# A change to a kernel

A Trainium2 kernel in raw Bass. Each change is traced through the code before it is run; then its result is given, and at the end why.

## The inputs

The reference program's inputs, by name, type and shape:

~~~text
x: float32 [16, 256, 256]
ctx_1024: float32 [16, 256, 256]
g_xattn: float32 [1]
g_ffn: float32 [1]
L0_xattn_w_q: float32 [256, 256]
L0_xattn_b_q: float32 [256]
L0_xattn_w_k: float32 [256, 256]
L0_xattn_b_k: float32 [256]
L0_xattn_w_v: float32 [256, 256]
L0_xattn_b_v: float32 [256]
L0_xattn_w_o: float32 [256, 256]
L0_xattn_b_o: float32 [256]
L0_ffn_conf_w: float32 [8, 256]
L0_ffn_conf_b: float32 [8]
L0_ffn_gate_w: float32 [8, 1024, 256]
L0_ffn_up_w: float32 [8, 1024, 256]
L0_ffn_down_w: float32 [8, 256, 1024]
L0_ffn_wealth: float32 [8]
~~~

## The kernel

This version passes the check below. Parts that the changes do not touch are left out, as marked.

~~~python
import concourse.bass as bass
from concourse import mybir
from contextlib import ExitStack
BATCHES, SEQ, D = 16, 256, 256
HEADS, DK = 16, 16
EXPERTS, INNER = 8, 1024
P = 128
TOKENS = BATCHES * SEQ
HC = D // P
QT = SEQ // P
SLOT = 32
GROUPS = HEADS * SLOT // P
HPG = P // SLOT
STACK = 64
HPP = P // STACK
HPAIRS = HEADS // HPP
SHIFT = 3 * DK
TILE = 256
TT = TILE // P
FIRST = P
REGION = TOKENS + TILE
STAGES = 3
EARLY = 2
KNOWN = 13
ROW = 272
COMB = D
TOKCOL = D + EXPERTS
NFIRST, NCONST = 6, 13
BLOCKS = P // DK // HPP
MISC = 3
IC = INNER // P
PAIRS = IC // 2
WCOLS = 3 * HC * INNER
EPS = 1e-5
FAR = -3.0e38
fp32 = mybir.dt.float32
f32r = mybir.dt.float32r
i32 = mybir.dt.int32
ALU = mybir.AluOpType
ACT = mybir.ActivationFunctionType
AX = mybir.AxisListType
def build_program(nc, x, ctxT, wq, wk, wv, wo, bq, bk, bv, bo, confT, conf_b, wealth, g_attn, g_ffn,
                  gate_T, up_T, down_T, ident, tri, expert_row, expert_no, token_no, ones_at, pick_rows, pad_rows, out):
    disp = nc.dram_tensor("dispatched", [EXPERTS * REGION, ROW], fp32, kind="Internal").ap()
    with ExitStack() as keep:
        def sb(stack, name, shape, dt=fp32):
            return stack.enter_context(nc.sbuf_tensor(name, shape, dt))
        def sem(name):
            return keep.enter_context(nc.semaphore(name))
        stage = [sb(keep, f"stage{i}", [P, WCOLS]) for i in range(EARLY)]
        idn = sb(keep, "idn", [P, P])
        pads = sb(keep, "pads", [P, ROW])
        counts = sb(keep, "counts", [P, EXPERTS], i32)
        tiles = sb(keep, "tiles", [P, EXPERTS], i32)
        early_weight = sb(keep, "early_weight", [P, 16])
        early_token = sb(keep, "early_token", [P, 16], i32)
        s_stage = [[sem(f"stage{b}_loaded{n}") for n in range(3)] for b in range(STAGES)]
        s_split = [sem(f"weights_split{n}") for n in range(3)]
        s_hi = sem("weights_hi")
        s_padded = [sem("low_experts_padded"), sem("high_experts_padded")]
        third = WCOLS // 3
        def load_third(eng, e, n, to):
            of = (gate_T, up_T, down_T)[n][e % EXPERTS]
            eng.dma_start(to[:, n * third:(n + 1) * third], of).then_inc(s_stage[e % STAGES][n], 16)
# ... lines 65 to 71 stand in the diff
        def _(sp):
            experts[0](sp, *attention[0](sp))
        @block.tensor
        def _(pe):
            experts[1](pe, *attention[1](pe))
        @block.scalar
        def _(act):
            experts[2](act, *attention[2](act))
        @block.vector
        def _(dve):
# ... lines 82 to 88 stand in the diff
    def wait_ge(self, semaphore, value):
        if not isinstance(value, int):
            self.eng.reg_mov(self.register, value)
            value = self.register
        self.eng.wait_ge(*self.seen)
        self.eng.wait_ge(semaphore, value)
def attention_stage(nc, sb_in, sem, load_third, stage, disp, out, x, ctxT, wq, wk, wv, wo,
                    bq, bk, bv, bo, confT, conf_b, wealth, g_attn, g_ffn, ident, tri,
                    expert_row, expert_no, token_no, ones_at, pick_rows, pad_rows, idn, pads, s_padded, counts, tiles):
    with ExitStack() as own:
        def sb(name, shape, dt=fp32):
            return sb_in(own, name, shape, dt)
        cT = [sb(f"ctxT{i}", [P, HC, SEQ]) for i in range(2)]
        wq_s = sb("wq_s", [P, HC, D])
        wk_s = sb("wk_s", [P, HC, D])
        wv_s = sb("wv_s", [P, HC, D])
        xn = sb("xn", [P, QT, D])
        xT = sb("xT", [P, HC, SEQ])
        dense = {what: sb(f"{what}_dense", [P, HC, SEQ]) for what in "QK"}
        x_all = sb("x_all", [P, BATCHES, QT, D])
        high = {what: sb(f"{what}_high", [P, HC, SEQ], f32r) for what in "QK"}
        rest = {what: sb(f"{what}_rest", [P, HC, SEQ], f32r) for what in "QK"}
        picks = {what: sb(f"picks_{what}", [P, QT, P], f32r) for what in ("Q high", "Q rest", "K high", "K rest")}
        q = [sb(f"queries{i}", [P, HPAIRS, SEQ], f32r) for i in range(2)]
        k = [sb(f"keys{i}", [P, HPAIRS, SEQ], f32r) for i in range(2)]
        probs = [sb(f"probs{i}", [P, HPG, QT, SEQ]) for i in range(2)]
        wo_s = sb("wo_s", [P, HC, D])
        bq_s = sb("bq_s", [P, HC])
        bk_s = sb("bk_s", [P, HC])
        bv_s = sb("bv_s", [P, D])
        bo_s = sb("bo_s", [P, D])
        conf_s = sb("conf_s", [P, HC, EXPERTS])
        cb_s = sb("cb_s", [P, QT, EXPERTS])
        wealth_s = sb("wealth_s", [P, QT, EXPERTS])
        eoff = sb("eoff", [P, QT, EXPERTS])
        eno = sb("eno", [P, QT, EXPERTS])
        tok = sb("tok", [P, BATCHES * QT], i32)
        tri_s = sb("tri_s", [P, P])
        before = sb("before", [P, P], f32r)
# ... lines 128 to 172 left out
        scores = own.enter_context(nc.psum_tensor("scores", [P, HPP * QT, SEQ], fp32))
# ... lines 174 to 176 left out
        names = """x_loaded x_rest_loaded ctx_loaded consts_loaded pads_loaded pads_stored consts_made constants_ready
            misc_written ln_stats ln_chain ln_scaled ln_done ln2_chain ln2_stats ln2_scaled
            ln2_done bias_added q_split k_split high_chain unit_written unit_read first_loaded picks_loaded picks_ready half_made shifted max_scored max_taken pv_done pv_read
            sums_inverted first_rows_padded extra_known x2_stored sigmoid_half_ready route_chain masks_ready second_ready
            rows_chain rows_ready scattered count_chain counted values_made
            scale_chain scale2_chain""".split()
        s = {n: sem(n) for n in names}
        misc_read = [sem(f"misc_read{n}") for n in range(MISC)]
# ... lines 185 to 187 left out
        class Use:
# ... lines 189 to 198 left out
            def free(self, eng, what):
                n, uses = self.place(what)
                if not (isinstance(uses, int) and uses == 0):
# ... lines 202 to 209 left out
        def units_before(b):
            last = isinstance(b, int) and b == BATCHES - 1
            return b * len(UNITS) + (2 * len(STACKS) if not last else len(STACKS))
        def unit(b, what):
            order = [n for n in UNITS if n not in STACKS] if isinstance(b, int) and b >= BATCHES - 2 else UNITS
            return units_before(b) + order.index(what)
        def is_last(b):
            return isinstance(b, int) and b == BATCHES - 1
        def has_two_homes(b):
            return is_last(b)
# ... lines 220 to 238 left out
        ITER14 = Use(without(AHEAD), after_all(full_use(BATCHES - 3)))
# ... lines 240 to 242 left out
        def over_batches(eng, body):
            body(0, 0, ITER0, True, True, False, False)
            body(1, 1, ITER1, True, True, True, False)
            with eng.Fori(1, BATCHES // 2 - 1) as i:
                for b, par in ((i * 2, 0), (i * 2 + 1, 1)):
                    body(b, par, full_use(b), True, True, True, True)
            body(BATCHES - 2, 0, ITER14, False, True, True, True)
            body(BATCHES - 1, 1, ITER15, False, False, True, True)
        def of_batch(b, t):
            return x_all[:, bass.ds(b, 1), t, :].rearrange("p o d -> p (o d)")
        def is_first(b):
            return isinstance(b, int) and b == 0
# ... lines 255 to 263 left out
        def attention_over(eng):
            eng.wait_ge(s["counted"], 1)
            eng.wait_ge(s["second_ready"], BATCHES)
            eng.wait_ge(s["scattered"], BATCHES * 16 * 2 * QT)
            eng.wait_ge(s["x2_stored"], 16 * BATCHES)
        def pad_experts(eng, experts):
            eng.wait_ge(s["pads_loaded"], 16)
            eng.wait_ge(s["counted"], 1)
            for e in experts:
                n = eng.value_load(counts[0:1, e:e + 1], min_val=0, max_val=TOKENS)
                eng.dma_start(disp[bass.ds(n + e * REGION, TILE)].rearrange("(t p) d -> p t d", p=P),
                              pads[:].unsqueeze(1).to_broadcast([P, TT, ROW])).then_inc(s_padded[2 * e // EXPERTS], 16)
        def sync_attention(sp):
            def load_x(b, loaded="x_loaded"):
                sp.dma_start(x_all[:, b], x[b].rearrange("(t p) d -> p t d", p=P)).then_inc(s[loaded], 16)
            def load(of_all, name):
                for to, of in of_all:
                    sp.dma_start(to, of).then_inc(s[name], 16)
            def load_ctx(b, par):
                if not is_first(b):
                    sp.wait_ge(s["ctx_loaded"], b * 16)
                sp.dma_start(cT[par][:], ctxT[bass.ds(b, 1)].rearrange("o (c p) s -> p (o c) s", p=P)).then_inc(s["ctx_loaded"], 16)
            load_x(0)
            first = ((idn[:], ident), (wk_s[:], wk.rearrange("(c p) n -> p c n", p=P)), (bk_s[:], bk),
                     (wq_s[:], wq.rearrange("(c p) n -> p c n", p=P)), (bq_s[:], bq), (ones_row[:], ones_at))
            assert len(first) == NFIRST
            load(first[:1], "first_loaded")
            load_ctx(0, 0)
            load(first[1:], "first_loaded")
            load(((probs[0][:, :, 0, :], pick_rows),), "picks_loaded")
            load_ctx(1, 1)
            sp.wait_ge(s["x_loaded"], 16)
            load_x(1)
            consts = ((wv_s[:], wv.rearrange("(c p) n -> p c n", p=P)), (bv_s[:], bv),
                      (gates[:, 0:1], g_attn), (gates[:, 1:2], g_ffn), (bo_s[:], bo),
                      (wo_s[:], wo.rearrange("(c p) n -> p c n", p=P)),
                      (conf_s[:], confT.rearrange("(c p) n -> p c n", p=P)), (cb_s[:], conf_b),
                      (wealth_s[:], wealth), (eoff[:], expert_row), (eno[:], expert_no),
                      (tri_s[:], tri), (tok[:], token_no))
            assert len(consts) == NCONST
            load(consts, "consts_loaded")
            load(((pads[:], pad_rows),), "pads_loaded")
            def store_shift(b, par, use):
                use.read(sp, "MT")
                for u in range(HPP):
                    row_ = u * STACK + SHIFT
                    sp.dma_start(q[par][row_:row_ + 1].bitcast(fp32), max_rows[u * HPAIRS:(u + 1) * HPAIRS].bitcast(fp32)).then_inc(s["shifted"], 16)
            for b in range(2, BATCHES):
                load_x(b, "x_rest_loaded")
            store_shift(0, 0, PRO1)
            sp.wait_ge(s["pads_loaded"], 16)
            sp.dma_start(out[TOKENS:], pads[:, 0:D]).then_inc(s["pads_stored"], 16)
            for e in range(EARLY):
                sp.dma_start(disp[e * REGION:e * REGION + FIRST], pads[:]).then_inc(s["first_rows_padded"], 16)
            def store_residual(b, use):
                use.read(sp, "WO")
                sp.dma_start(out[bass.ds(b * SEQ, SEQ)].rearrange("(t p) d -> p t d", p=P),
                             x_all[:, bass.ds(b, 1)].rearrange("p o t d -> p (o t) d")).then_inc(s["x2_stored"], 16)
            def body(b, par, use, ahead, nxt, back, late):
# ... lines 323 to 328 stand in the diff
                    store_shift(b + 1, 1 - par, use)
            over_batches(sp, body)
            sp.wait_ge(s["scattered"], KNOWN * 16 * 2 * QT)
            return (lambda: store_residual(BATCHES - 1, EPILOGUE), lambda: pad_experts(sp, range(EXPERTS // 2)))
        def tensor_attention(pe):
            mm = nc.tensor.matmul
            def turn(source, what, use):
                use.free(pe, what)
                for t in range(QT):
                    for c in range(HC):
                        last = nc.tensor.transpose(use.bank(what)[:, c, t * P:(t + 1) * P], source[:, t, c * P:(c + 1) * P], idn[:])
                last.then_inc(s["misc_written"], 1)
            def turn_x(b, use):
                pe.wait_ge(s["ln_done"], b * QT + QT)
                turn(xn, "TX", use)
            def project(weights, source, what, use):
                use.free(pe, what)
                for o in range(HC):
                    for c in range(HC):
                        last = mm(use.bank(what)[:, o, :], weights[:, c, o * P:(o + 1) * P], source[:, c, :], start=c == 0, stop=c == HC - 1)
                last.then_inc(s["misc_written"], 1)
            def project_q(use):
                use.read(pe, "TX")
                project(wq_s, xT, "Q", use)
            def project_k(b, par, use):
                pe.wait_ge(s["ctx_loaded"], b * 16 + 16)
                project(wk_s, cT[par], "K", use)
            def project_v(par, use):
                use.free(pe, "V")
                for t in range(QT):
                    for c in range(HC):
                        last = mm(use.bank("V")[:, t, :], cT[par][:, c, t * P:(t + 1) * P], wv_s[:, c, :], start=c == 0, stop=c == HC - 1)
                last.then_inc(s["misc_written"], 1)
            def write_unit(n):
                if not (isinstance(n, int) and n == 0):
                    pe.wait_ge(s["unit_read"], n)
            def stack(b, what, c, n):
# ... lines 366 to 368 left out
                for i in range(QT):
                    for part, source in (("high", high), ("rest", rest)):
                        for half in range(HPP):
# ... lines 372 to 375 left out
            def max_scores(b, par, pair, units):
# ... lines 377 to 380 left out
                for t in range(QT):
                    for u in range(HPP):
# ... lines 383 to 385 left out
            def turn_maxima(b, use):
                pe.wait_ge(s["max_taken"], b * HPAIRS + HPAIRS)
                use.free(pe, "MT")
                for t in range(QT):
                    last = nc.tensor.transpose(use.bank("MT")[0:HEADS, 0, t * P:(t + 1) * P], max_neg[:, t, :], idn[:])
                last.then_inc(s["misc_written"], 1)
            def score(b, par, pair):
                if pair == 0:
                    pe.wait_ge(s["shifted"], b * (16 * HPP) + 16 * HPP)
                if has_two_homes(b) and pair > 0:
                    if pair == 1:
                        pe.wait_ge(s["max_taken"], BATCHES * HPAIRS)
# ... lines 398 to 401 left out
                for t in range(QT):
                    for u in range(HPP):
# ... lines 404 to 416 left out
            def turn_heads(b, t, use):
# ... lines 418 to 420 left out
                for g in range(GROUPS):
                    last = nc.tensor.transpose(use.bank(f"TO{t}")[:, g // 2, (g % 2) * P:(g % 2 + 1) * P], oS[:, g, t * P:(t + 1) * P], idn[:])
# ... lines 423 to 456 left out
            pe.wait_ge(s["first_loaded"], 16 * NFIRST)
# ... lines 458 to 478 left out
            def body(b, par, use, ahead, nxt, back, late):
# ... lines 480 to 488 left out
                if is_last(b):
# ... lines 490 to 512 left out
                if is_last(b):
# ... lines 514 to 537 left out
            last_batch = BATCHES - 1
# ... lines 539 to 544 left out
            def count_rows():
                pe.wait_ge(s["rows_ready"], BATCHES)
# ... lines 547 to 552 left out
        def scalar_attention(act):
            def exps(b, pair):
# ... lines 555 to 558 left out
                at = pair % 2 * HPP
                nc.scalar.activation(probs[g % 2][:, at:at + HPP].rearrange("p u t s -> p (u t) s"), home(b, pair),
# ... lines 561 to 571 left out
            def norm_x2(b, par):
                act.wait_ge(s["ln2_scaled"], b + 1)
                if not (isinstance(b, int) and b < 2):
# ... lines 575 to 606 left out
            act.wait_ge(s["first_loaded"], 16 * NFIRST)
# ... lines 608 to 658 left out
            def out_of_last():
                read_whole(oT[:], "TN", EPILOGUE)
                second_weight(BATCHES - 2)
            over_batches(act, body)
            return (out_of_last, lambda: norm_x2(BATCHES - 1, (BATCHES - 1) % 2), lambda: read_whole(x2T[:], "TX2", EPILOGUE),
                    lambda: sigmoid(EPILOGUE), lambda: second_weight(BATCHES - 1))
        def vector_attention(dve):
            V = nc.vector
            alone = Alone(dve, "dve_awaited", (s["x_loaded"], 16))
# ... lines 668 to 670 left out
            def stats_x(b):
                if isinstance(b, int) and b < 2:
                    dve.wait_ge(s["x_loaded"], b * 16 + 16)
                else:
                    dve.wait_ge(s["x_rest_loaded"], 16 * (BATCHES - 2))
                if not is_first(b):
                    alone.wait_ge(s["ln_stats"], b)
                link = chain(alone, "ln_chain", QT, b)
                for t in range(QT):
                    link(V.bn_stats(stats[:, t, :], of_batch(b, t)))
                if not is_first(b):
                    alone.wait_ge(s["ln_done"], b * QT)
# ... lines 683 to 692 left out
            def residual(b, use):
# ... lines 694 to 700 left out
                use.read(alone, "WO")
                link = chain(alone, "ln2_chain", QT, b)
# ... lines 703 to 713 left out
            def maxima(b, pair):
                dve.wait_ge(s["max_scored"], b * HPAIRS + (pair + 1))
                to = max_neg[:].rearrange("p t (u n) -> p u t n", u=HPP)[:, :, :, pair]
                V.tensor_reduce(to, maxps[:], AX.X, ALU.max, negate=True).then_inc(s["max_taken"], 1)
            def read_maxima(b, use):
                use.written(dve, "MT")
                if not is_first(b):
                    dve.wait_ge(s["shifted"], b * (16 * HPP))
# ... lines 722 to 810 left out
            def body(b, par, use, ahead, nxt, back, late):
# ... lines 812 to 814 left out
                if is_last(b):
# ... lines 816 to 826 left out
                max_of_next(2)
                if late:
                    first_choice(b - 2)
                max_of_next(3)
                if late:
                    second_choice(b - 2)
                if back:
                    residual(b - 1, use)
                max_of_next(4)
                if late:
                    positions(b - 2, par, use)
                max_of_next(5)
                max_of_next(6)
                max_of_next(7)
                if nxt:
                    read_maxima(b + 1, use)
                if back:
                    read_logits(b - 1, use)
            b = BATCHES - 1
            def out_of_last():
                norm_heads(b, 0, EPILOGUE)
                norm_heads(b, 1, EPILOGUE)
                first_choice(b - 1)
                second_choice(b - 1)
                residual(b, EPILOGUE)
                positions(b - 1, 1 - b % 2, EPILOGUE)
            def route_last():
                read_logits(b, EPILOGUE)
                first_choice(b)
                second_choice(b)
                positions(b, b % 2, EPILOGUE2)
            def count():
                EPILOGUE2.written(dve, "COUNT")
                link = chain(dve, "count_chain", 2, 0)
                link(V.tensor_copy(counts[:], EPILOGUE2.bank("COUNT")[:, 0, 0:EXPERTS]))
                link(V.tensor_scalar(tiles[:], EPILOGUE2.bank("COUNT")[:, 0, 0:EXPERTS], float(TILE - 1 - FIRST), None, ALU.add))
# ... lines 863 to 869 stand in the diff
                alone.wait_ge(s[stats_ready], b + 1)
                link = chain(alone, name, 3, b)
                link(G.tensor_scalar(rstd_[:], mv_[:, :, 1], EPS, None, ALU.add))
                link(G.tensor_tensor(rstd_[:], rstd_[:], minus_half[:], ALU.pow))
                link(G.tensor_tensor(shift_[:], mv_[:, :, 0], rstd_[:], ALU.mult))
                G.tensor_scalar(shift_[:], shift_[:], -1.0, None, ALU.mult).then_inc(s[done], 1)
            def scale_x(b):
                scale_of(b, "scale_chain", "ln_stats", mv, rstd, shift, "ln_scaled")
            def add_bias(b):
                pool.wait_ge(s["ln_done"], b * QT + QT)
                xb = x_all[:, bass.ds(b, 1)].rearrange("p o t d -> p (o t) d")
                G.tensor_tensor(xb, xb, bo_s[:].unsqueeze(1).to_broadcast([P, QT, D]), ALU.add).then_inc(s["bias_added"], 1)
            def split(b, what, use, units):
                use.read(alone, what)
                if not is_first(b):
                    alone.wait_ge(s["unit_written"], units)
                G.tensor_copy(high[what][:], dense[what][:]).then_inc(s["high_chain"], 1)
                alone.wait_ge(s["high_chain"], b * 2 + (1 if what == "K" else 2))
                G.tensor_tensor(rest[what][:], dense[what][:], high[what][:].bitcast(fp32),
                                ALU.subtract).then_inc(s["q_split" if what == "Q" else "k_split"], 1)
            def scatter(b, par):
                alone.wait_ge(s["rows_ready"], b + 1)
                for t in range(QT):
                    for c in range(2):
                        pool.indirect_dma_start(disp, bass.IndirectOffsetOnAxis(posi[:, c, t:t + 1], axis=0),
                                                row[par][:, t, :], None).then_inc(s["scattered"], 16)
            G.memset(minus_half[:], -0.5).then_inc(s["half_made"], 1)
# ... lines 897 to 906 stand in the diff
            pool.wait_ge(s["values_made"], 1)
            add_bias(0)
# ... lines 909 to 927 stand in the diff
                scatter(BATCHES - 1, (BATCHES - 1) % 2)
                pad_experts(pool, range(EXPERTS // 2, EXPERTS))
            over_batches(pool, body)
            scale_of(BATCHES - 1, "scale2_chain", "ln2_stats", mv2, rstd2, shift2, "ln2_scaled")
            return scatter_next_to_last, scatter_last
        handed = dict(over=attention_over, s=s, units=units_before(BATCHES - 1) + sum(n not in STACKS for n in UNITS))
        return sync_attention, tensor_attention, scalar_attention, vector_attention, gpsimd_attention, handed
def expert_stage(nc, sb_in, sem, load_third, disp, out, idn, tiles, stage, s_stage, s_hi, s_split, s_padded,
                 early_weight, early_token, handed):
    with ExitStack() as own:
        def sb(name, shape, dt=fp32):
            return sb_in(own, name, shape, dt)
        xg = sb("xg", [P, TT, ROW])
        x_early = sb("x_early", [P, HC, EARLY * FIRST])
        silu = [sb(f"silu{i}", [P, 2, TILE]) for i in range(2)]
# ... lines 943 to 956 stand in the diff
        noted_weight = sb("noted_weight", [P, TT])
        noted_token = sb("noted_token", [P, TT], i32)
        note = sb("note", [P, 4])
        gate = [own.enter_context(nc.psum_tensor(f"gate{i}", [P, 2, TILE], fp32)) for i in range(2)]
        up = [own.enter_context(nc.psum_tensor(f"up{i}", [P, 2, TILE], fp32)) for i in range(2)]
        turned = own.enter_context(nc.psum_tensor("turned", [P, HC, TILE], fp32))
        down = [own.enter_context(nc.psum_tensor(f"down{i}", [P, 512], fp32)) for i in range(TT)]
        flip = own.enter_context(nc.psum_tensor("flip", [P, IC // 2, FIRST], fp32))
        attention_over, s = handed["over"], handed["s"]
        s_rows = sem("rows_loaded")
        s_turned = sem("rows_turned")
        s_xhi = sem("x_hi_ready")
        s_xlo = sem("x_lo_ready")
        s_noted = sem("weights_and_tokens_noted")
        s_moved = sem("weights_and_tokens_moved")
        s_pair = sem("gate_up_written")
        s_silu = sem("silu_done")
        s_made = sem("gate_up_empty")
        s_hhi = sem("h_hi_ready")
        s_hlo = sem("h_lo_ready")
        s_flip = sem("h_turned")
        s_flipped = sem("h_turned_read")
        s_down = sem("down_written")
        s_y_rest = sem("down_rest_read")
        s_y = sem("down_read")
        s_added = sem("added")
        s_first_added = sem("first_added")
        s_own_hi = [sem(f"expert{e}_weights_hi") for e in range(EARLY)]
        s_own_split = [[sem(f"expert{e}_weights_split{n}") for n in range(3)] for e in range(EARLY)]
        third = WCOLS // 3
        HALVES = [(0, 0), (1, 0), (0, 1), (1, 1), (2, 0), (2, 1)]
        def part(n, half):
            start = n * third + half * (third // 2)
            return slice(start, start + third // 2)
        def weights(of, mat):
            return of[:, mat * third:(mat + 1) * third].rearrange("p (c n) -> p c n", c=IC if mat == 2 else HC)
        def wait_stage(eng, e, n):
            eng.wait_ge(s_stage[e % STAGES][n], 16 * (e // STAGES + 1))
        ORDER = [*range(EARLY, EXPERTS), *range(EARLY)]
        def splits_before(e):
            return e - EARLY
        def firsts_by(e):
            return e + 1 if e >= EARLY else EXPERTS
        def over_tiles(eng, name, first, rest, before_rest=None):
            r = eng.alloc_register(name)
            eng.reg_mov(r, 0)
            for e in ORDER:
                if e >= EARLY:
                    before = eng.snap(r)
                    first(e, before, before + e)
                count = eng.value_load(tiles[0:1, e:e + 1], min_val=0, max_val=TOKENS // TILE)
                with eng.If(count > 0):
                    if before_rest:
                        before_rest(e, eng.snap(r))
                    with eng.Fori(0, count) as j:
                        done = eng.snap(r)
                        rest(e, j, done, done + firsts_by(e))
                        eng.reg_add(r, r, 1)
            return eng.snap(r)
        def over_tiles_hinted(eng, name, first, rest, before_rest):
            r = eng.alloc_register(name)
            has_rest = eng.alloc_register(name + "_has_rest")
            eng.reg_mov(r, 0)
            for e in ORDER:
                count = eng.value_load(tiles[0:1, e:e + 1], min_val=0, max_val=TOKENS // TILE)
                eng.reg_alu(has_rest, count, 1, op=ALU.min)
                to_branch = eng.mark_branch_hint_location(hint=has_rest)
                if e >= EARLY:
                    before = eng.snap(r)
                    first(e, before, before + e)
                body, end = f"{name}_rest_{e}", f"{name}_end_{e}"
                eng.br_lt(count, 1, on_true=end, on_false=body).branch_hint(to_branch)
                with nc.body(body, valid_engines=[eng.engine]):
                    before_rest(e, eng.snap(r))
                    with eng.Fori(0, count) as j:
                        done = eng.snap(r)
                        rest(e, j, done, done + firsts_by(e))
                        eng.reg_add(r, r, 1)
                nc.switch_bb(end)
# ... lines 1036 to 1041 stand in the diff
            def first(e, r, n):
                sp.wait_ge(s_noted, n)
                if e == EXPERTS // 2:
                    sp.wait_ge(s_padded[1], 16 * (EXPERTS // 2))
                load_rows(e * REGION)
            def rest(e, j, r, n):
                sp.wait_ge(s_noted, n)
                load_rows(j * TILE + (e * REGION + FIRST))
            for e in range(EARLY):
                sp.dma_start(xg[:, e], disp[e * REGION:e * REGION + FIRST]).then_inc(s_rows, 16)
            store_last()
            pad_low()
            sp.wait_ge(s["pads_stored"], 16)
            attention_over(sp)
            sp.wait_ge(s_padded[0], 16 * (EXPERTS // 2))
            done = over_tiles(sp, "sp_count", first, rest)
            sp.wait_ge(s_noted, done + EXPERTS)
            load_rows(0)
        def tensor_experts(pe, turn_last_heads, turn_last_normed, project_last_out, turn_last_x2, last_logits,
                           last_ranks, count_rows):
            mm = nc.tensor.matmul
            def turn_rows(after_load, tiles_turned=1):
                pe.wait_ge(s_rows, after_load)
                for t in range(TT):
                    for c in range(HC):
                        last = nc.tensor.transpose(turned[:, c, t * P:(t + 1) * P], xg[:, t, c * P:(c + 1) * P], idn[:])
                last.then_inc(s_turned, tiles_turned)
            def gate_up(pair, n):
                pe.wait_ge(s_made, n * PAIRS + (pair + 1))
                for mat, bank in ((0, gate[pair % 2]), (1, up[pair % 2])):
                    for i in range(2):
                        cols = slice((2 * pair + i) * P, (2 * pair + i + 1) * P)
                        terms = [(w, r, c) for w, r in ((hi, x_hi), (hi, x_lo), (lo, x_hi)) for c in range(HC)]
                        for m, (w, r, c) in enumerate(terms):
                            last = mm(bank[:, i, :], weights(w, mat)[:, c, cols], r[:, c, :],
                                      start=m == 0, stop=m == len(terms) - 1)
                last.then_inc(s_pair, 1)
            def contract(pair, r_before, n):
# ... lines 1080 to 1089 left out
                if pair == PAIRS - 1:
                    last.then_inc(s_down, 1)
# ... lines 1092 to 1102 left out
            def before_rest(e, r):
                for n in range(3):
                    if e < EARLY:
                        pe.wait_ge(s_own_split[e][n], 2)
                    else:
                        pe.wait_ge(s_split[n], 2 * (splits_before(e) + 1))
            def first_gate_up(e, half, n):
                pe.wait_ge(s_made, n * PAIRS + (half + 1))
                w = stages[e % STAGES]
# ... lines 1112 to 1119 left out
            def flip_h(e, half, n):
                pe.wait_ge(s_made, n * PAIRS + (2 * half + 4))
                pe.wait_ge(s_flipped, 2 * e + half)
                for i in range(IC // 2):
                    last = nc.tensor.transpose(flip[:, i, :], h[half][:].rearrange("p a b -> p (a b)")[:, i * P:(i + 1) * P], idn[:])
                last.then_inc(s_flip, 1)
            def first_contract(e, half, pieces):
                pe.wait_ge(s_flipped, 2 * e + half + 1)
                w = weights(stages[e % STAGES], 2)
# ... lines 1129 to 1132 left out
            def first(e, r, n):
# ... lines 1134 to 1143 left out
                first_contract(e, 1, range(IC // 2)).then_inc(s_down, 1)
            def early_product(e, half, mat):
# ... lines 1146 to 1149 left out
                for c in range(HC):
                    last = mm(early_bank((gate, up)[mat], e, half)[:].rearrange("p a b -> p (a b)"),
                              x_early[:, c, e * FIRST:(e + 1) * FIRST],
                              weights(stages[e], mat)[:, c, half * (INNER // 2):(half + 1) * (INNER // 2)],
# ... lines 1154 to 1156 left out
            def early_flip(e, half):
# ... lines 1158 to 1160 left out
                for i in range(IC // 2):
                    last = nc.tensor.transpose(early_bank(gate, e, 0)[:].rearrange("p a b -> p (a b)")[:, i * P:(i + 1) * P],
                                               h[half][:].rearrange("p a b -> p (a b)")[:, i * P:(i + 1) * P], idn[:])
                last.then_inc(s_flip, 1)
            def early_contract(e, half, pieces):
                wait_stage(pe, e, 2)
                pe.wait_ge(s_flipped, 2 * e + half + 1)
                w = weights(stages[e], 2)
# ... lines 1169 to 1174 left out
            pe.wait_ge(s["unit_read"], handed["units"])
# ... lines 1176 to 1188 left out
            early_contract(0, 1, range(IC // 2)).then_inc(s_down, 1)
# ... lines 1190 to 1200 left out
            early_contract(1, 1, range(IC // 2)).then_inc(s_down, 1)
# ... lines 1202 to 1205 left out
        def scalar_experts(act, out_of_last, norm_last, read_last_x2, last_sigmoid, last_second_weight):
# ... lines 1207 to 1217 left out
            def round_part(e, m, half, done):
                wait_stage(act, e, m)
                nc.scalar.activation(hi[:, part(m, half)], stages[e % STAGES][:, part(m, half)], ACT.Copy).then_inc(done, 1)
            def before_rest(e, r):
                if e < EARLY:
                    act.wait_ge(s_down, r + EXPERTS)
                    for m in range(3):
                        act.wait_ge(s_split[m], 2 * splits_before(EXPERTS))
                    for m, half in HALVES:
                        round_part(e + EXPERTS, m, half, s_own_hi[e])
            def first(e, r, n):
                def round_weights(*halves):
                    for m, half in halves:
                        round_part(e, m, half, s_hi)
# ... lines 1232 to 1239 left out
                act.wait_ge(s_down, n)
# ... lines 1241 to 1270 left out
        def vector_experts(dve, out_of_last, route_last, count):
# ... lines 1272 to 1278 left out
            def next_rows(r, n, firsts):
                dve.wait_ge(s_noted, n + 1)
                dve.wait_ge(s_added, r * (16 * TT) + 16)
                dve.wait_ge(s_first_added, 16 * (firsts - 1))
# ... lines 1283 to 1286 left out
                dve.wait_ge(s_down, n + 1)
# ... lines 1288 to 1303 left out
            def rest_part(e, m, half, done):
                V.tensor_tensor(lo[:, part(m, half)], stages[e % STAGES][:, part(m, half)],
# ... lines 1306 to 1311 left out
            def rest_of_weights(e, *halves):
                for m, half in halves:
                    dve.wait_ge(s_hi, len(HALVES) * splits_before(e) + HALVES.index((m, half)) + 1)
                    rest_part(e, m, half, s_split)
# ... lines 1316 to 1324 left out
                first_h(1)
                rest_of_weights(e, *HALVES[4:])
                next_rows(r, n, e)
                V.tensor_scalar(y[:, 0, :], down[0][:, 0:D], weight[:, 0:1], None, ALU.mult).then_inc(s_y, TT)
            def early_h(e, half):
                if e > 0:
                    dve.wait_ge(s_flipped, 2 * e)
                dve.wait_ge(s_silu, e * PAIRS + (2 * half + 2))
                V.tensor_tensor(h[half][:], silu[half][:], early_bank(up, e, half)[:], ALU.mult).then_inc(s_made, 2)
            def early_y(e):
                dve.wait_ge(s_down, e + 1)
                V.tensor_scalar(y[:, e, :], early_bank(up, e, 0)[:].rearrange("p a b -> p (a b)")[:, 0:D], early_weight[:, e:e + 1],
                                None, ALU.mult).then_inc(s_y, TT)
            out_of_last()
            V.memset(note[:], 0.0).then_inc(s_made, 2)
            dve.wait_ge(s_rows, 16 * EARLY)
            dve.wait_ge(s_xhi, EARLY)
            V.tensor_copy(early_token[:, 0:EARLY], xg[:, 0:EARLY, TOKCOL].bitcast(i32))
            for e in range(EARLY):
                last = V.tensor_copy(early_weight[:, e:e + 1], xg[:, e, COMB + e:COMB + e + 1])
            last.then_inc(s_noted, EARLY)
            early_h(0, 0)
            early_h(0, 1)
            route_last()
            dve.wait_ge(s_noted, EARLY)
            early_y(0)
            count()
            early_h(1, 0)
            early_h(1, 1)
            early_y(1)
            attention_over(dve)
            rest_of_rows(EARLY + 1)
            over_tiles(dve, "dve_count", first, rest, before_rest)
        def gpsimd_experts(pool, scatter_next_to_last, scatter_last):
            alone = Alone(pool, "pool_awaited2", (s_stage[0][0], 16))
            def wait_added(firsts, r, t=0):
# ... lines 1361 to 1391 stand in the diff
                                        y[:, 0, :], None, compute_op=ALU.add).then_inc(s_first_added, 16)
            def rest(e, j, r, n):
                for t in range(TT):
                    pool.wait_ge(s_y, n * TT + (t + 1))
                    wait_added(firsts_by(e), r, t)
                    pool.indirect_dma_start(out, bass.IndirectOffsetOnAxis(token[:, t:t + 1], axis=0),
# ... lines 1398 to 1404 stand in the diff
    import numpy as np
    import concourse.bacc as bacc
    from concourse.bass_utils import run_bass_kernel_spmd
    def a(value):
        return np.asarray(value)
    blocks = P // DK
    heads = [blocks * c + i for c in range(HC) for i in range(blocks)]
    def head_columns(w):
        return np.ascontiguousarray(w.reshape(HEADS, DK, D)[heads].reshape(D, D).T)
    def head_rows(b):
        return np.ascontiguousarray(b.reshape(HEADS, DK)[heads].reshape(HC, P).T)
    def on_partitions(row, repeat=1):
        return np.ascontiguousarray(np.broadcast_to(np.tile(row.reshape(-1), repeat), (P, row.size * repeat)))
    def by_partition(w):
        e, rows, cols = w.shape
        return np.ascontiguousarray(w.transpose(0, 2, 1).reshape(e, cols // P, P, rows).transpose(0, 2, 1, 3).reshape(e, P, -1))
    pad_rows = np.zeros((P, ROW), np.float32)
    pad_rows[:, TOKCOL] = np.arange(TOKENS, TOKENS + P, dtype=np.int32).view(np.float32)
    pick_rows = np.zeros((P, 2, 2, QT, P), np.float32)
    for n, terms in enumerate((((0, 2), (1,)), ((0, 1), (2,)))):
        for part in range(2):
            for i in range(BLOCKS):
                for u in range(HPP):
                    for term in terms[part]:
                        for dim in range(DK):
                            pick_rows[DK * (HPP * i + u) + dim, n, part, i % QT, STACK * u + DK * term + dim] = 1
    ones_at = np.zeros((P, 1), np.float32)
    ones_at[SHIFT::STACK] = 1
    experts = np.arange(EXPERTS, dtype=np.float32)
    arrays = {
        "x": a(x),
        "ctxT": np.ascontiguousarray(a(ctx_1024).transpose(0, 2, 1)),
        "wq": head_columns(a(L0_xattn_w_q)),
        "wk": head_columns(a(L0_xattn_w_k)),
        "wv": np.ascontiguousarray(a(L0_xattn_w_v).T),
# ... lines 1440 to 1454 left out
        "expert_row": on_partitions(experts * REGION, QT),
        "expert_no": on_partitions(experts, QT),
# ... lines 1457 to 1467 left out
    return result.results[0]["out"][:TOKENS].reshape(BATCHES, SEQ, D)
~~~

## The check

Each version is built for the chip and then run in the instruction-level simulator with its race detector on. The run must end, and the outputs must be finite and agree with the reference within bounds. A version can fail by a data race, a semaphore race, a deadlock, NaN or inf, wrong values, a read of memory that it has not written, or a refusal by the build. The simulator fills memory that was never written with NaN and refuses most reads of bytes that still belong to an earlier tile.

## Change 1, to the kernel above

~~~diff
--- before.py
+++ after.py
@@ -65,7 +65,7 @@
         *attention, handed = attention_stage(nc, sb, sem, load_third, stage, disp, out, x, ctxT, wq, wk, wv, wo,
                         bq, bk, bv, bo, confT, conf_b, wealth, g_attn, g_ffn, ident, tri,
                         expert_row, expert_no, token_no, ones_at, pick_rows, pad_rows, idn, pads, s_padded, counts, tiles)
-        experts = expert_stage(nc, sb, sem, load_third, disp, out, idn, tiles, stage, s_stage, s_hi, s_split, s_padded,
+        *experts, load_ahead = expert_stage(nc, sb, sem, load_third, disp, out, idn, tiles, stage, s_stage, s_hi, s_split, s_padded,
                                early_weight, early_token, handed)
         block = keep.enter_context(nc.Block())
         @block.sync
@@ -82,7 +82,7 @@
             experts[3](dve, *attention[3](dve))
         @block.gpsimd
         def _(pool):
-            experts[4](pool, *attention[4](pool))
+            experts[4](pool, *attention[4](pool, load_ahead))
 class Alone:
     def __init__(self, eng, name, seen):
         self.eng, self.seen, self.register = eng, seen, eng.alloc_register(name)
@@ -323,6 +323,8 @@
                 if ahead:
                     sp.wait_ge(s["misc_written"], use.before)
                     load_ctx(b + 2, par)
+                if is_last(b):
+                    sp.wait_ge(s["x2_stored"], 16 * (BATCHES - 2))
                 if back:
                     store_residual(b - 1, use)
                 if nxt:
@@ -863,7 +865,7 @@
                 V.tensor_single_scalar(tiles[:], tiles[:], TILE.bit_length() - 1, ALU.arith_shift_right).then_inc(s["counted"], 1)
             over_batches(dve, body)
             return out_of_last, route_last, count
-        def gpsimd_attention(pool):
+        def gpsimd_attention(pool, load_ahead):
             G = nc.gpsimd
             alone = Alone(pool, "pool_awaited", (s["half_made"], 1))
             def scale_of(b, name, stats_ready, mv_, rstd_, shift_, done):
@@ -897,10 +899,6 @@
             pool.wait_ge(s["half_made"], 1)
             scale_x(0)
             scale_x(1)
-            pool.wait_ge(s["first_loaded"], 16 * NFIRST)
-            pool.wait_ge(s["ctx_loaded"], 32)
-            for n in range(3):
-                load_third(pool, 0, n, stage[0])
             pool.wait_ge(s["consts_loaded"], 16 * NCONST)
             pool.wait_ge(s["consts_made"], 2)
             G.tensor_scalar(bo_s[:], bo_s[:], tg[:, 0:1], None, ALU.mult).then_inc(s["values_made"], 1)
@@ -909,19 +907,28 @@
             add_bias(1)
             pool.wait_ge(s["first_rows_padded"], 16 * EARLY)
             def body(b, par, use, ahead, nxt, back, late):
+                if isinstance(b, int) and b >= BATCHES - 2:
+                    pool.wait_ge(s["shifted"], (b + 1) * (16 * HPP))
+                    if b == BATCHES - 2:
+                        for n in range(3):
+                            load_third(pool, 0, n, stage[0])
+                    else:
+                        pool.wait_ge(s["x2_stored"], 16 * (BATCHES - 2))
+                        load_ahead(pool)
                 if ahead:
                     scale_x(b + 2)
                     split(b + 2, "K", use, units_before(b) + (UNITS.index("K1") + 1 - len(UNITS)))
                 if back:
                     scale_of(b - 1, "scale2_chain", "ln2_stats", mv2, rstd2, shift2, "ln2_scaled")
+                if isinstance(b, int) and b == BATCHES - 2:
+                    for n in range(3):
+                        load_third(pool, 1, n, stage[1])
                 if ahead:
                     split(b + 2, "Q", use, units_before(b))
                 if late:
                     scatter(b - 2, par)
                 if ahead:
                     add_bias(b + 2)
-                if isinstance(b, int) and b in (0, 1, BATCHES - 2):
-                    load_third(pool, 1, min(b, 2), stage[1])
             def scatter_next_to_last():
                 scatter(BATCHES - 2, BATCHES % 2)
             def scatter_last():
@@ -943,14 +950,18 @@
         h = [sb(f"h{i}", [P, 2, TILE]) for i in range(2)]
         hT = [sb(f"hT{i}", [P, IC // 2, FIRST]) for i in range(2)]
         y = sb("y", [P, TT, D])
+        sb("gap0", [P, 192])
         stages = stage + [sb(f"stage{i}", [P, WCOLS]) for i in range(EARLY, STAGES)]
+        sb("gap1", [P, 32])
         x_full = sb("x_full", [P, HC, FIRST])
         x_hi = sb("x_hi", [P, HC, TILE], f32r)
         x_lo = sb("x_lo", [P, HC, TILE], f32r)
         y_rest = sb("y_rest", [P, TT, D])
         h_hi = sb("h_hi", [P, IC, TILE], f32r)
+        sb("gap2", [P, 224])
         split = sb("w_split", [P, 2, WCOLS], f32r)
         hi, lo = split[:, 0, :], split[:, 1, :]
+        sb("gap3", [P, 32])
         h_lo = sb("h_lo", [P, IC, TILE], f32r)
         weight = sb("weight", [P, TT])
         token = sb("token", [P, TT], i32)
@@ -1036,6 +1047,9 @@
             return eng.snap(r)
         def early_bank(of, e, half):
             return of[(e + half) % 2]
+        def load_slot(pool, e):
+            for n in range(3):
+                load_third(pool, e, n, stages[e % STAGES])
         def sync_experts(sp, store_last, pad_low):
             def load_rows(first_row):
                 sp.dma_start(xg[:], disp[bass.ds(first_row, TILE)].rearrange("(t p) d -> p t d", p=P)).then_inc(s_rows, 16)
@@ -1361,31 +1375,30 @@
                 alone.wait_ge(s_added, r * (16 * TT) + 16 * (t + 1))
                 pool.wait_ge(s_first_added, 16 * (firsts - 1))
             def load_weights(e):
-                for n in range(3):
-                    load_third(pool, e, n, stages[e % STAGES])
+                load_slot(pool, e)
             scatter_next_to_last()
-            pool.wait_ge(s["x2_stored"], 16 * BATCHES)
-            load_weights(EARLY)
             scatter_last()
             def add_early(e, done):
                 pool.wait_ge(s_y, e * TT + TT)
                 pool.indirect_dma_start(out, bass.IndirectOffsetOnAxis(early_token[:, e:e + 1], axis=0),
                                         y[:, e, :], None, compute_op=ALU.add).then_inc(done, 16)
             pool.wait_ge(s["pads_stored"], 16)
+            pool.wait_ge(s["x2_stored"], 16 * BATCHES)
             add_early(0, s_added)
-            pool.wait_ge(s_down, 1)
+            pool.wait_ge(s_added, 16)
+            add_early(1, s_first_added)
+            pool.wait_ge(s_down, EARLY)
+            pool.wait_ge(s_rows, 16 * EARLY + 16)
             load_weights(EARLY + 1)
-            pool.wait_ge(s_added, 16)
-            pool.wait_ge(s_down, 2)
-            load_weights(EARLY + 2)
-            add_early(1, s_first_added)
             attention_over(pool)
             def first(e, r, n):
-                if e > EARLY:
-                    alone.wait_ge(s_down, n)
+                alone.wait_ge(s_down, n)
+                if e == EARLY:
+                    pool.wait_ge(s_rows, 16 * EARLY + 32)
+                else:
                     for m in range(3):
                         pool.wait_ge(s_split[m], 2 * splits_before(e))
-                    load_weights(e + STAGES - 1)
+                load_weights(e + STAGES - 1)
                 pool.wait_ge(s_y, n * TT + TT)
                 wait_added(e, r)
                 pool.indirect_dma_start(out, bass.IndirectOffsetOnAxis(token[:, 0:1], axis=0),
@@ -1398,7 +1411,8 @@
                                             y[:, t, :], None, compute_op=ALU.add).then_inc(s_added, 16)
             done = over_tiles(pool, "pool_count", first, rest)
             wait_added(EXPERTS, done)
-        return sync_experts, tensor_experts, scalar_experts, vector_experts, gpsimd_experts
+        return (sync_experts, tensor_experts, scalar_experts, vector_experts, gpsimd_experts,
+                lambda pool: load_slot(pool, EARLY))
 def kernel(x, ctx_1024, g_xattn, g_ffn, L0_xattn_w_q, L0_xattn_b_q, L0_xattn_w_k, L0_xattn_b_k,
            L0_xattn_w_v, L0_xattn_b_v, L0_xattn_w_o, L0_xattn_b_o, L0_ffn_conf_w, L0_ffn_conf_b,
            L0_ffn_gate_w, L0_ffn_up_w, L0_ffn_down_w, L0_ffn_wealth):
~~~

### Trace

1. Hunks in order.
 - Build code: `expert_stage` now also returns `load_ahead`, which is handed to `attention[4]`.
 - `sp` body: at b = 15, a wait for `x2_stored` >= 16*14 before the store of batch 14.
 - Pool prologue: the loads of expert 0 into `stage[0]` go, with the waits on `first_loaded` and `ctx_loaded`.
 - Pool body: at b = 14 and 15, waits on `shifted`. Loads of experts 0 and 1 happen at b = 14, and `load_ahead` (expert 2, `stages[2]`) at b = 15 after `x2_stored` >= 224. The pieces of expert 1 at b = 0, 1, 14 go.
 - SBUF of the expert stage: `gap0` 768 B, `gap1` 128 B, `gap2` 896 B, `gap3` 128 B.
 - `load_slot` is added.
 - Pool expert prologue: expert 3 loads later, expert 4 loads inside `first(2)`, with waits on `s_rows` 48 and 64.
 - The return tuple has six items.

2. Unpacking. `*experts, load_ahead` takes five functions and the lambda, and `experts[4]` is still `gpsimd_experts`. `stages` is a local list bound before the block runs. This closes.

3. Can the wait for `x2_stored` >= 224 be met by a mixture of stores? Body 1 stores batch 0 and body 14 stores batch 13, so 14 stores are issued before body 15. `sp` itself waits for 224 before it issues the fifteenth. The Trainium skill's DMA page says only the full count means the data landed; here 224 is all that can have been posted. This closes.

4. Do the `shifted` waits hang or mix?
 - Pool at b = 14 waits for 15*32 = 480. `store_shift(14)` is in `sp` body 13 and rests on pool work of bodies up to 13.
 - `store_shift(15)` needs `read_maxima(15)`, which itself waits for `shifted` >= 15*32, so the two batches cannot fill each other's count.
 - Pool at b = 15 waits for 512. That needs `sp` body 14, where vector runs `residual(13)` and `positions(12)` before `read_maxima(15)`. The pool work those need is issued by body 14. No cycle.

5. Where does `stage2` lie? Both stages allocate on a stack from the same base, as attention's `own` is closed first. Expert offsets in bytes: xg 0 to 2176, x_early to 4224, silu to 8320, h to 12416, hT to 16512, y to 18560, gap0 to 19328, stage2 to 43904.
 Attention: cT to 4096, wq, wk, wv to 10240, xn to 12288, xT to 14336, dense to 18432, x_all 18432 to 51200 at 2048 a batch. So stage2 covers x_all batches 0 to 12.
 Their stores are complete by step 3. The other reader, the normalisation of x2, precedes `read_logits(12)` at the end of vector body 13, and `read_maxima(15)`, behind `shifted` 512, is later on that engine. The load is ordered after all of them. This closes for stage2.

6. The gaps also move everything after `y`: gap1 to 44032, x_full to 45056, x_hi to 47104, x_lo to 49152, y_rest to 51200, h_hi to 59392, gap2 to 60288, w_split to 109440, gap3 to 109568, h_lo to 117760, then weight, token, noted_weight, noted_token, note. With tensors rounded to 32 B, note is at 117888 to 117904; unrounded it is at 117792 to 117808.

7. What of attention is there? high 51200 to 55296, rest to 59392, picks to 63488, q to 79872, k to 96256, probs to 112640, wo_s to 114688, bq_s and bk_s to 114752 (rounded), bv_s to 115776, bo_s to 116800, five tensors of 64 B to 117120, tok to 117248, tri_s to 117760, `before` 117760 to 118272. Unrounded, `before` is 117712 to 118224. Either way note lies inside `before`. Without the 1920 B of gaps, note was at 115968, inside `bo_s`, whose last reader is the pool's `add_bias(15)` in body 13.

8. Is note written while `before` is needed? Vector runs `out_of_last()`, then `V.memset(note[:], 0.0).then_inc(s_made, 2)`, and only later `route_last()`, which holds `positions(b, b % 2, EPILOGUE2)` for batch 15. The tensor engine has a `last_ranks` step. `before` is a `[P, P]` f32r tile next to the triangle `tri_s`, shaped as the rank matmul's operand; the line of that matmul is left out. If it reads `before`, the batch 15 ranks are computed after the memset has zeroed four columns (32 to 35 with rounding) on all partitions.

9. Race or data fault? The memset follows `positions(14)`, which needed the ranks of batch 14, and precedes the masks of batch 15 on the same engine, which the rank matmul must await. The accesses look ordered, so the effect is in the data.
 Four tokens of a tile lose their prefix count and get slots that earlier tokens own. Their own slots in `dispatched` are written by nobody. `counts` still includes them, so the padding starts at n, above the holes. `dispatched` is Internal DRAM, filled with NaN where never written. `load_rows` reads the hole, NaN and a token field that nobody wrote.

10. Remaining places: pool experts.
 - `s_rows` >= 48 needs `sp` `first(2)`: `s_noted` >= 2, `attention_over(sp)` (scatters already issued by pool) and `s_padded[0]`, which `sp` supplies. No pool work behind the wait is needed.
 - `s_rows` >= 64 needs `s_noted` >= 3, the noting of expert 2's rows. The vector's `next_rows(0, 2, 2)` needs `s_added` 16 and `s_first_added` 16, both from the early adds ahead of it. No cycle shows.
 - Expert 3 reuses `stage[0]` after `s_down` >= 2 and expert 4 reuses `stage[1]` after `s_down` >= n = 2, so the early readers are done.
 - `add_early(0)` waits for `x2_stored` 256, so the accumulates follow the stores.

11. Removed waits: `first_loaded` and `ctx_loaded` on pool guarded only the timing of the `stage[0]` load. `alone` in the expert part waits for `s_stage[0][0]` >= 16, posted from body 14 on. This closes.

12. Weighing. Ordering and early loads hold. The one finding is the layout: the gaps slide `note` from dead `bo_s` onto `before`, and its memset comes ahead of the last batch's ranks. It would be met on every schedule, provided the unseen rank matmul reads `before`. The expected sign is colliding slots, unwritten rows and NaN from `dispatched`; wrong finite values or a bad index are the near alternatives.

Verdict before the run: it produces NaN or inf (chance of passing: 36 in 100).

### Result

The version read memory that it had not written, or went out of bounds.

~~~text
RuntimeError: Attempt to read data for sbuf tensor before (id: 50) accessed memory that's potentially conflicting with
  - note (line 47, 
~~~

## Trying a fix

Steps 6 to 9 found this overlap: the cut message names `before` (id 50) as read after `note`, line 47 going with `note`, touched it. The memset destroys rank data still needed. A repair can place `note` over a dead tensor; the start of `gap2` lies over the first of `picks`.

~~~diff
--- before.py
+++ after.py
@@ -959,5 +959,6 @@
         y_rest = sb("y_rest", [P, TT, D])
         h_hi = sb("h_hi", [P, IC, TILE], f32r)
-        sb("gap2", [P, 224])
+        note = sb("note", [P, 4])
+        sb("gap2", [P, 216])
         split = sb("w_split", [P, 2, WCOLS], f32r)
         hi, lo = split[:, 0, :], split[:, 1, :]
@@ -968,5 +969,4 @@
         noted_weight = sb("noted_weight", [P, TT])
         noted_token = sb("noted_token", [P, TT], i32)
-        note = sb("note", [P, 4])
         gate = [own.enter_context(nc.psum_tensor(f"gate{i}", [P, 2, TILE], fp32)) for i in range(2)]
         up = [own.enter_context(nc.psum_tensor(f"up{i}", [P, 2, TILE], fp32)) for i in range(2)]
~~~

`note` moves to byte 59392, over `picks`, whose last reads likely feed the batch 15 maxima that vector took before its memset. With 32 B rounding, 864 + 32 keeps the 896 B span, so later offsets hold. The other small tensors over `before` are likely written only after `attention_over(dve)`. The risk is a left-out later reader of `picks`, or an ordering fault in the early loads that the first stop hid. Chance of passing: 77 in 100.

The patched version passed the check.

The run confirms that moving `note` off `before` closes the fault. It was not run on a chip. A place over a dead tensor is one repair, not the only one: a place shared with no attention tensor, if the memory has room for it, would also remove the overlap. The patch cures by order, since `note` now shares bytes with `picks`; that their last read is over rests on left-out lines, and the pass bears it out. The early loads stay. `weight`, `token`, `noted_weight` and `noted_token` still lie over `before`, safe only while their first writes, left out, follow its last read.

## Why change 1 failed

The deciding rule is the check's: most reads of bytes that now belong to another tile are refused, this read of `before` among them. In the passing kernel `note` lay on `bo_s`, whose last printed reader, `add_bias(15)`, was over before the memset, as that version's pass bears out. The 1920 B of gaps move `note` onto `before`, which is still to be read.

A chip would likely be harmed too, by the code's order: four columns of `before` would be zero for the last batch's ranks. That is not run.

The trace in hindsight. The trace found the right overlap but predicted the wrong sign: a refused read was reported, not NaN. Steps 6 to 8 decided it, and their offsets recount correctly.

Step 12 is false in "The expected sign is colliding slots, unwritten rows and NaN from `dispatched`": the check refuses the read of `before` itself, before any rank goes wrong. Step 9's "so the effect is in the data" passes over the same ownership rule; its chain of slots and holes is not run.

Steps 8 and 12 rested on an unseen rank matmul. The message settles that `before` is read in conflict with `note`, though not by which line. The patched version passed with the early loads and the waits of the change untouched, so no second fault showed in this check.

To carry over. When padding tiles shift a later stage's layout over an earlier stage's, recompute which old tile each shifted tile lands on, and check that its first write is ordered after the last read of what the old tile holds in those bytes. Otherwise the simulator can refuse a later read of them through the old tile, ahead of any wrong value, or report a race where nothing orders the two.
